# A change to a kernel

A Trainium2 kernel in Tile for eight cores. Each change is traced through the code before it is run; then its result is given, and at the end why.

## The inputs

From the reference program:

~~~python
kernel_name = 'mk_seq_preln_d1_jaxref_r8_4f601a'
_drawn_inputs = setup_float32
def setup_float32(seed: int=0):
    np.random.seed(seed)
    _w = jnp.asarray
    def _L0_attn_setup():
        import jax, jax.numpy as jnp
        import numpy as np
        DIM = 128
        B, T = (4, 512)
        CAP = 10.0
        EPS_N = 1e-06
        EPS_RMS = 1e-08
        def softcap(x, a=CAP):
            return a * jnp.tanh(x / a)
        key = jax.random.key(0)
        k1, k2 = jax.random.split(key)
        x = jax.random.normal(k1, (B, T, DIM), dtype=jnp.float32)
        W = jax.random.normal(k2, (DIM, 4 * DIM), dtype=jnp.float32) / np.sqrt(DIM)
        b = jnp.zeros((4 * DIM,), dtype=jnp.float32)
        input_bias = -jnp.ones((DIM,), dtype=jnp.float32)
        scale = jnp.ones((DIM,), dtype=jnp.float32)
        return {'x': x, 'W': W, 'b': b, 'input_bias': input_bias, 'scale': scale}
    _L0_attn_in = _L0_attn_setup()
    def _L0_ffn_setup():
        import jax, jax.numpy as jnp
        import numpy as np
        B, S, D, H, E, K, F = (1, 128, 128, 16, 8, 2, 512)
        def layernorm(x, g, b, eps=1e-05):
            m = x.mean(-1, keepdims=True)
            v = ((x - m) ** 2).mean(-1, keepdims=True)
            return (x - m) * jax.lax.rsqrt(v + eps) * g + b
        key = jax.random.key(0)
        ks = jax.random.split(key, 8)
        n = lambda k, shape, sc: jax.random.normal(k, shape, dtype=jnp.float32) * sc
        return {'x': n(ks[0], (B, S, D), 1.0), 'w_qkv': n(ks[1], (D, 3 * D), D ** (-0.5)), 'w_o': n(ks[2], (D, D), D ** (-0.5)), 'g1': jnp.ones((D,), jnp.float32), 'b1': jnp.zeros((D,), jnp.float32), 'wg': n(ks[3], (D, E), D ** (-0.5)), 'w1': n(ks[4], (E, D, F), D ** (-0.5)), 'bb1': jnp.zeros((E, F), jnp.float32), 'w2': n(ks[5], (E, F, D), F ** (-0.5)), 'bb2': jnp.zeros((E, D), jnp.float32), 'g2': jnp.ones((D,), jnp.float32), 'b2': jnp.zeros((D,), jnp.float32)}
    _L0_ffn_in = _L0_ffn_setup()
    _d = {'L0_attn_x': _L0_attn_in['x'], 'L0_attn_W': _L0_attn_in['W'], 'L0_attn_b': _L0_attn_in['b'], 'L0_attn_input_bias': _L0_attn_in['input_bias'], 'L0_attn_scale': _L0_attn_in['scale'], 'L0_ffn_w_qkv': _L0_ffn_in['w_qkv'], 'L0_ffn_w_o': _L0_ffn_in['w_o'], 'L0_ffn_g1': _L0_ffn_in['g1'], 'L0_ffn_b1': _L0_ffn_in['b1'], 'L0_ffn_wg': _L0_ffn_in['wg'], 'L0_ffn_w1': _L0_ffn_in['w1'], 'L0_ffn_bb1': _L0_ffn_in['bb1'], 'L0_ffn_w2': _L0_ffn_in['w2'], 'L0_ffn_bb2': _L0_ffn_in['bb2'], 'L0_ffn_g2': _L0_ffn_in['g2'], 'L0_ffn_b2': _L0_ffn_in['b2']}
    _x0 = _d['L0_attn_x']
    _d['L0_attn_x'] = jax.random.normal(jax.random.fold_in(jax.random.key(0), 1), (32, 256, 128), dtype=_x0.dtype)
    del _x0
    return _d
def setup_float32(seed=0):
    import zlib
    import numpy as np
    out = dict(_drawn_inputs(seed))
    spreads = {'L0_attn_b': (0.0, 0.1),
     'L0_attn_input_bias': (-1.0, 0.6),
     'L0_attn_scale': (1.0, 0.2),
     'L0_ffn_g1': (1.0, 0.2),
     'L0_ffn_b1': (0.0, 0.1),
     'L0_ffn_bb1': (0.0, 0.427),
     'L0_ffn_bb2': (0.0, 0.301),
     'L0_ffn_g2': (1.0, 0.2),
     'L0_ffn_b2': (0.0, 0.1)}
    factors = {}
    for name, (base, spread) in spreads.items():
        noise = np.random.default_rng([zlib.crc32(name.encode()), seed]).standard_normal(out[name].shape)
        drawn = base * np.exp(spread * noise) if base else spread * noise
        out[name] = jnp.asarray(drawn.astype(out[name].dtype))
    for name, factor in factors.items():
        out[name] = (out[name] * factor).astype(out[name].dtype)
    return out
def setup_inputs():
    return {k: jnp.asarray(v).astype(jnp.bfloat16) for k, v in setup_float32(0).items()}
~~~

## The kernel

This version passes the check below.

~~~python
import contextlib
from concourse import bass, mybir
from concourse.libnrt import PhysicalAddress, get_dma_mask_from_physical, logical_to_physical_core_id
from concourse.masks import make_identity
BF = mybir.dt.bfloat16
F32 = mybir.dt.float32
I32 = mybir.dt.int32
U32 = mybir.dt.uint32
ACT = mybir.ActivationFunctionType
OP = mybir.AluOpType
AX = mybir.AxisListType
LO, HI = 1e-30, 1e30
def input_shard_spec():
    return {"L0_attn_x": (("core_a", "core_b", "hbm"), None, None)}
def kernel(tc, ins, outs):
    nc = tc.nc
    x_d = ins["L0_attn_x"]
    out_d = outs[0]
    NB, S, D, E = 4, 256, 128, 8
    V, G, A, P, SY = nc.vector, nc.gpsimd, nc.scalar, nc.tensor, nc.sync
    def after(later, earlier):
        tc.add_manual_dep(later.ins, earlier.ins.name,
                          mybir.DependencyInfo(mybir.DependencyClass.NoSync, mybir.DependencyReason.DATA), reason="table order")
    es = contextlib.ExitStack()
    with es:
        cst = es.enter_context(tc.sbuf_pool(name="cst", bufs=1))
        wk = es.enter_context(tc.sbuf_pool(name="wk", bufs=2))
        per = es.enter_context(tc.sbuf_pool(name="per", bufs=1))
        front = es.enter_context(contextlib.ExitStack())
        front.enter_context(tc.block(name="front", schedule_with_timeline_sim=True))
        load_a = A.preload_act_table_set("natural_log_exp_and_others")
        x_n = per.tile([128, 8, D], BF, name="x_n")
        SY.dma_start(out=x_n[:, 0:2], in_=x_d[0].rearrange("(t p) d -> p t d", p=128))
        SY.dma_start(out=x_n[:, 2:4], in_=x_d[1].rearrange("(t p) d -> p t d", p=128))
        W = cst.tile([128, 512], BF, name="W")
        SY.dma_start(out=W[:], in_=ins["L0_attn_W"][:, :])
        SY.dma_start(out=x_n[:, 4:8], in_=x_d[2:4].rearrange("b (t p) d -> p (b t) d", p=128))
        rA = cst.tile([32, 128], BF, name="rA")
        G.memset(rA[:], 0.0)
        rB = cst.tile([64, 128], BF, name="rB")
        SY.dma_start(out=rA[1:5, :], in_=ins["L0_attn_b"][:].rearrange("(g d) -> g d", d=128))
        SY.dma_start(out=rA[0:1, :], in_=ins["L0_attn_input_bias"][:].unsqueeze(0))
        G.memset(rB[:], 0.0)
        SY.dma_start(out=rB[0:1, :], in_=ins["L0_attn_scale"][:].unsqueeze(0))
        SY.dma_start(out=rB[1:2, :], in_=ins["L0_ffn_g1"][:].unsqueeze(0))
        SY.dma_start(out=rB[2:3, :], in_=ins["L0_ffn_b1"][:].unsqueeze(0))
        SY.dma_start(out=rB[32:64, :], in_=ins["L0_ffn_bb1"][:, :].rearrange("e (c p) -> (e c) p", p=128))
        x_sb = per.tile([128, 8, D], BF, name="x_sb")
        SY.dma_start(out=x_sb[:].rearrange("p (b t) d -> p b (t d)", t=2), in_=x_d[:].rearrange("b (p t) d -> p b (t d)", t=2))
        wqkv = cst.tile([128, 384], BF, name="wqkv")
        SY.dma_start(out=wqkv[:], in_=ins["L0_ffn_w_qkv"][:, :])
        wo = cst.tile([128, 128], BF, name="wo")
        SY.dma_start(out=wo[:], in_=ins["L0_ffn_w_o"][:, :])
        wg = cst.tile([128, E], BF, name="wg")
        SY.dma_start(out=wg[:], in_=ins["L0_ffn_wg"][:, :])
        w1 = cst.tile([128, E, 512], BF, name="w1")
        w2 = cst.tile([128, E, 4, 128], BF, name="w2")
        for q in range(2):
            SY.dma_start(out=w1[:, 4 * q:4 * q + 4], in_=ins["L0_ffn_w1"][4 * q:4 * q + 4].rearrange("e d f -> d e f"))
            SY.dma_start(out=w2[:, 4 * q:4 * q + 4], in_=ins["L0_ffn_w2"][4 * q:4 * q + 4].rearrange("e (c f) d -> f e c d", f=128))
        bb2 = cst.tile([E, 128], BF, name="bb2")
        SY.dma_start(out=bb2[:], in_=ins["L0_ffn_bb2"][:, :])
        g2 = cst.tile([128, 128], BF, name="g2")
        SY.dma_start(out=g2[:], in_=ins["L0_ffn_g2"][:].partition_broadcast(128))
        b2 = cst.tile([128, 128], BF, name="b2")
        SY.dma_start(out=b2[:], in_=ins["L0_ffn_b2"][:].partition_broadcast(128))
        ident = cst.tile([128, 128], BF, name="ident")
        make_identity(nc, ident[:])
        mhalf = cst.tile([128, 8], F32, name="mhalf")
        G.memset(mhalf[:], -0.5)
        ebase = cst.tile([128, 4], F32, name="ebase")
        G.memset(ebase[:], 2.718281828459045)
        iota8 = cst.tile([128, E], I32, name="iota8")
        G.iota(iota8[:], pattern=[[1, E]], base=0, channel_multiplier=0)
        io8 = cst.tile([128, E], F32, name="io8")
        G.tensor_copy(out=io8[:], in_=iota8[:])
        ones1 = cst.tile([128, 1], BF, name="ones1")
        V.memset(ones1[:], 1.0)
        eps5 = cst.tile([128, 1], F32, name="eps5")
        V.memset(eps5[:], 1e-5)
        eps8 = cst.tile([128, 1], F32, name="eps8")
        V.memset(eps8[:], 1e-8)
        v9 = per.tile([128, 8, 16, 9], BF, name="v9")
        G.memset(v9[:], 1.0)
        hs = cst.tile([128, 2, 4], F32, name="hs")
        hm = cst.tile([128, 2, 4, 256], BF, name="hm")
        x1 = per.tile([128, 8, D], F32, name="x1")
        xn2 = per.tile([128, 8, D], BF, name="xn2")
        hT = per.tile([128, NB * S], BF, name="hT")
        wgt = per.tile([128, 8, E], F32, name="wgt")
        oN = per.tile([128, 8, D], BF, name="oN")
        acc = per.tile([128, 8, D], F32, name="acc")
        pcB = cst.tile([128, 64], F32, name="pcB")
        gb = cst.tile([128, 4], F32, name="gb")
        dscale = cst.tile([128, 128], BF, name="dscale")
        rd_all = per.tile([128, NB, 2, 16], F32, name="rd_all")
        GRP = ((0, 2), (2, 1), (3, 1))
        mine = [per.tile([128, 2 * n, D], BF, name="mine%d" % i) for i, (_, n) in enumerate(GRP)]
        every = [per.tile([128, 8, n, 2 * D], BF, name="every%d" % i) for i, (_, n) in enumerate(GRP)]
        ps = es.enter_context(tc.psum_pool(name="ps", bufs=2))
        ps1 = es.enter_context(tc.psum_pool(name="ps1", bufs=1))
        gates, lnx, last_g = [], [], [None]
        def stats(src, nm, aft=None):
            n = len(src)
            st = wk.tile([128, n, 6], F32, name=nm + "st")
            mv = wk.tile([128, n, 2], F32, name=nm + "mv")
            for t in range(n):
                i = V.bn_stats(out=st[:, t], in_=src[t])
                if aft is not None:
                    after(i, aft)
            for t in range(n):
                V.bn_aggr(out=mv[:, t], in_=st[:, t])
            return mv
        def rstd_pool(mv, nm):
            n = mv.shape[1]
            rs = wk.tile([128, n], F32, name=nm + "rs")
            ve = wk.tile([128, n], F32, name=nm + "ve")
            G.tensor_scalar(out=ve[:], in0=mv[:, :, 1], scalar1=1e-5, scalar2=1.0, op0=OP.add, op1=OP.mult)
            G.tensor_tensor(out=rs[:], in0=ve[:], in1=mhalf[:, 0:n], op=OP.pow)
            return rs
        def pow_act(src, power, eps, nm, scale=1.0, shape=(128, 2)):
            l = wk.tile(list(shape), F32, name=nm + "l")
            o = wk.tile(list(shape), F32, name=nm + "o")
            if eps is None:
                i = A.activation(out=l[:], in_=src, func=ACT.Ln, scale=scale)
            else:
                i = A.activation(out=l[:], in_=src, func=ACT.Ln, scale=scale, bias=eps[:, 0:1])
            j = A.activation(out=o[:], in_=l[:], func=ACT.Exp, scale=power)
            lnx.append((i, j))
            return o
        def col(ap, i):
            return ap[:, bass.ds(i, 1)].rearrange("p a d -> p (a d)")
        def unperm(ap):
            return ap.rearrange("d (t p) -> d p t", t=2)
        def tok(ap, t):
            return ap.rearrange("d (p t) -> d p t", t=2)[:, :, t]
        sg, h_v = {}, {}
        def ln1(b, mv, rs):
            xn = wk.tile([128, 2, D], BF, name="xn")
            for t in range(2):
                V.tensor_scalar(out=xn[:, t], in0=x_n[:, 2 * b + t], scalar1=mv[:, t, 0:1], scalar2=rs[:, t:t + 1], op0=OP.subtract, op1=OP.mult)
            xp = ps.tile([128, 256], BF, name="xp", tag="pa")
            for t in range(2):
                P.transpose(out=xp[:, t * 128:(t + 1) * 128], in_=xn[:, t], identity=ident[:])
            xnT = wk.tile([128, 256], BF, name="xnT")
            ev = V.tensor_copy(out=xnT[:], in_=xp[:])
            gA = ps.tile([128, 2, 256], F32, name="gA", tag="sc")
            gB = ps1.tile([128, 2, 256], F32, name="gB", tag=("nd", "pb")[b % 2])
            gp = {0: gA[:, 0], 1: gA[:, 1], 3: gB[:, 0], 2: gB[:, 1]}
            for g in (0, 1, 3, 2):
                P.matmul(gp[g], lhsT=W[:, g * 128:(g + 1) * 128], rhs=xnT[:], start=True, stop=True)
            r = []
            for g, s in ((0, 0.1), (1, 0.5), (3, 1.0), (2, 0.5)):
                o = wk.tile([128, 256], F32, name="g%d" % g, bufs=4)
                gates.append(A.activation(out=o[:], in_=gp[g], func=ACT.Tanh, scale=s, bias=gb[:, g:g + 1]))
                r.append(o)
                if g == 0:
                    Ei = wk.tile([128, 256], F32, name="Ei", bufs=4)
                    gates.append(A.activation(out=Ei[:], in_=o[:], func=ACT.Exp, scale=10.0))
                    r.append(Ei)
                elif g == 1:
                    F = wk.tile([128, 256], F32, name="F", bufs=4)
                    V.tensor_scalar(out=F[:], in0=o[:], scalar1=-0.5, scalar2=0.5, op0=OP.mult, op1=OP.add)
                    r.append(F)
            sg[b] = r
            return ev
        km_all = per.tile([128, NB, 4, 256], BF, name="km_all")
        qm_all = per.tile([128, NB, 4, 256], BF, name="qm_all")
        xT_all = per.tile([128, NB, 256], BF, name="xT_all")
        def pre_s(b):
            ti, Ei, tf, F, tz, to = sg[b]
            ET = wk.tile([128, 256], F32, name="ET", bufs=4)
            G.tensor_tensor(out=ET[:], in0=Ei[:], in1=tz[:], op=OP.mult)
            Mx = wk.tile([128, 256], F32, name="Mx")
            Nn = wk.tile([128, 256], F32, name="Nn", bufs=4)
            Cc = wk.tile([128, 256], F32, name="Cc")
            Co = wk.tile([128, 256], F32, name="Co", bufs=4)
            i0 = V.tensor_tensor_scan(out=Mx[:], data0=F[:], data1=Ei[:], initial=1.0, op0=OP.mult, op1=OP.max)
            i1 = V.tensor_tensor_scan(out=Nn[:], data0=F[:], data1=Ei[:], initial=0.0, op0=OP.mult, op1=OP.add)
            V.scalar_tensor_tensor(out=Nn[:], in0=Mx[:], scalar=1e-6, in1=Nn[:], op0=OP.mult, op1=OP.add)
            i2 = V.tensor_tensor_scan(out=Cc[:], data0=F[:], data1=ET[:], initial=0.0, op0=OP.mult, op1=OP.add)
            if b > 0:
                for i in (i0, i1, i2):
                    after(i, gate_v[min(b, 2)])
                og = wk.tile([128, 256], F32, name="og")
                A.activation(out=og[:], in_=to[:], func=ACT.Copy, scale=0.5, bias=0.5)
                G.tensor_tensor(out=Co[:], in0=og[:], in1=Cc[:], op=OP.mult)
                sg[b] += [Nn, Co]
                return
            V.scalar_tensor_tensor(out=Co[:], in0=to[:], scalar=1.0, in1=Cc[:], op0=OP.add, op1=OP.mult)
            rec = wk.tile([128, 256], F32, name="rec0", bufs=1)
            h = wk.tile([128, 256], BF, name="h")
            for q in range(2):
                z = slice(q * 128, (q + 1) * 128)
                V.reciprocal(out=rec[:, z], in_=Nn[:, z])
            for q in range(2):
                z = slice(q * 128, (q + 1) * 128)
                gate_v[1] = V.scalar_tensor_tensor(out=h[:, z], in0=Co[:, z], scalar=0.5, in1=rec[:, z], op0=OP.mult, op1=OP.mult)
            sg[b].append(h)
        gate_v = {}
        def pre_h(b):
            if b == 0:
                h = sg[b][-1]
            else:
                Nn, Co = sg[b][-2:]
                h = wk.tile([128, 256], BF, name="h")
                rec = pow_act(Nn[:], -1.0, None, "rn", shape=(128, 256))
                V.tensor_tensor(out=h[:], in0=Co[:], in1=rec[:], op=OP.mult)
            yield
            sq = wk.tile([128, 256], BF, name="sq")
            if b == 1:
                A.activation(out=sq[:], in_=h[:], func=ACT.Square)
            else:
                V.tensor_tensor(out=sq[:], in0=h[:], in1=h[:], op=OP.mult)
            hp = ps1.tile([128, 2, 136], F32, name="hp", tag="pb")
            for t in range(2):
                P.matmul(hp[:, t, 0:128], lhsT=tok(h[:], t), rhs=dscale[:], start=True, stop=True)
            for t in range(2):
                P.matmul(hp[:, t, 128:129], lhsT=tok(sq[:], t), rhs=ones1[:], start=True, stop=True)
            yield
            rinv = pow_act(hp[:, :, 128], -0.5, eps8, "ri", scale=1.0 / 128)
            for t in range(2):
                V.scalar_tensor_tensor(out=x1[:, 2 * b + t], in0=hp[:, t, 0:128], scalar=rinv[:, t:t + 1], in1=x_sb[:, 2 * b + t], op0=OP.mult, op1=OP.add)
        def pre_b(b):
            mv = stats([x1[:, 2 * b + t] for t in range(2)], "l2")
            rs = pow_act(mv[:, :, 1], -0.5, eps5, "l2r")
            for t in range(2):
                V.tensor_scalar(out=xn2[:, 2 * b + t], in0=x1[:, 2 * b + t], scalar1=mv[:, t, 0:1], scalar2=rs[:, t:t + 1], op0=OP.subtract, op1=OP.mult)
            yield
            xp2 = ps.tile([128, 256], BF, name="xp2", tag="pa")
            for t in range(2):
                P.transpose(out=xp2[:, t * 128:(t + 1) * 128], in_=xn2[:, 2 * b + t], identity=ident[:])
            xn2T = xT_all[:, b]
            V.tensor_copy(out=xn2T.rearrange("d (p t) -> d p t", t=2), in_=unperm(xp2[:]))
            qp = ps.tile([128, 256], F32, name="qp", tag="pa")
            kp = ps.tile([128, 256], F32, name="kp", tag="pa")
            for g, o in enumerate((qp, kp)):
                P.matmul(o[:], lhsT=wqkv[:, g * 128:(g + 1) * 128], rhs=xn2T, start=True, stop=True)
            vp = (ps1 if b == 0 else ps).tile([128, 2, 128], F32, name="vp", tag="nd" if b == 0 else "pa")
            for t in range(2):
                P.matmul(vp[:, t], lhsT=xn2T[:, t * 128:(t + 1) * 128], rhs=wqkv[:, 256:384], start=True, stop=True)
            qT = wk.tile([128, 256], BF, name="qT")
            V.tensor_copy(out=qT[:], in_=qp[:])
            for z in range(2):
                m = slice(2 * z, 2 * z + 2)
                i = V.tensor_tensor(out=qm_all[:, b, m], in0=hm[:, 0, m], in1=qT[:].unsqueeze(1).to_broadcast([128, 2, 256]), op=OP.mult)
            vo, vi = v9[:, 2 * b:2 * b + 2, :, 0:8], vp[:].rearrange("p t (h i) -> p t h i", i=8)
            if b == 0:
                gate_v[2] = i
                for j in range(4):
                    A.activation(out=km_all[:, b, j], in_=kp[:], func=ACT.Copy, scale=hs[:, 1, j:j + 1])
                    if j == 0:
                        A.activation(out=vo, in_=vi, func=ACT.Copy)
            else:
                kT = wk.tile([128, 256], BF, name="kT")
                A.activation(out=kT[:], in_=kp[:], func=ACT.Copy)
                V.tensor_tensor(out=km_all[:, b], in0=hm[:, 1], in1=kT[:].unsqueeze(1).to_broadcast([128, 4, 256]), op=OP.mult)
                yield
                V.tensor_copy(out=vo, in_=vi)
            yield
        def norm_o(o, rd, nd):
            V.reciprocal(out=rd, in_=nd[:, :, :, 8])
            V.tensor_tensor(out=o.rearrange("p t (h i) -> p t h i", i=8), in0=nd[:, :, :, 0:8],
                            in1=rd.unsqueeze(3).to_broadcast([128, 2, 16, 8]), op=OP.mult)
        def av(b, nd, hd, first, blocks):
            for lhsT, kt, qt in blocks:
                P.matmul(nd[:, qt, hd], lhsT=lhsT, rhs=v9[:, 2 * b + kt, hd], start=first, stop=False, skip_group_check=True)
                first = False
        def attn(b):
            qv, km = qm_all[:, b].rearrange("p m (t q) -> p t m q", t=2), km_all[:, b]
            nd = ps1.tile([128, 2, 16, 9], F32, name="nd")
            prev = None
            for u in range(9):
                if u < 8:
                    j, m = u // 2, 2 * (u % 2)
                    sc = ps.tile([128, 8, 128], F32, name="sc", tag="sc")
                    P.matmul(sc[:, 0:4], lhsT=km[:, j, 0:128], rhs=qv[:, :, m:m + 2], start=True, stop=True)
                    P.matmul(sc[:, 4:6], lhsT=km[:, j, 128:256], rhs=qv[:, 1, m:m + 2], start=True, stop=True)
                    pr = wk.tile([128, 3, 2, 128], BF, name="pr", bufs=6)
                    A.activation(out=pr[:], in_=sc[:, 0:6].rearrange("p (c h) q -> p c h q", h=2), func=ACT.Exp, scale=8 ** -0.5)
                    dv = pr[:, 0:3:2]
                    G.affine_select(out=dv, in_=dv, pattern=[[0, 2], [0, 2], [1, 128]], compare_op=OP.is_ge, fill=0.0, base=0, channel_multiplier=-1)
                    yield
                if u > 0:
                    for j in range(2):
                        av(b, nd, 2 * u - 2 + j, u == 1 and j == 0, ((prev[:, 0, j], 0, 0), (prev[:, 1, j], 0, 1), (prev[:, 2, j], 1, 1)))
                prev = pr
            norm_o(oN[:, 2 * b:2 * b + 2], rd_all[:, b], nd)
            yield
        def attn_exact(b):
            with tc.For_i(0, 4, 1) as m:
                nd = ps1.tile([128, 2, 4, 9], F32, name="nd")
                qx = wk.tile([128, 256], BF, name="qx", bufs=1)
                V.tensor_copy(out=qx[:].unsqueeze(1), in_=qm_all[:].rearrange("p b m q -> p (b m) q")[:, bass.ds(4 * b + m, 1)])
                kx = wk.tile([128, 4, 256], BF, name="kx", bufs=1)
                V.tensor_copy(out=kx[:].unsqueeze(1), in_=km_all[:, bass.ds(b, 1)])
                vx = wk.tile([128, 2, 4, 9], BF, name="vx", bufs=1)
                for j in range(4):
                    V.tensor_copy(out=vx[:, :, j], in_=v9[:, bass.ds(2 * b, 2)].rearrange("p t h i -> p t (h i)")[:, :, bass.ds(36 * j + 9 * m, 9)])
                for j in range(4):
                    for qt in range(2):
                        n = 128 * (qt + 1)
                        sc = ps.tile([128, 2, 512], F32, name="scx", tag="sc")
                        P.matmul(sc[:, 0, 0:n], lhsT=qx[:, qt * 128:qt * 128 + 128], rhs=kx[:, j, 0:n], start=True, stop=True)
                        sx = wk.tile([128, 256], F32, name="sx")
                        V.tensor_scalar_mul(sx[:, 0:n], sc[:, 0, 0:n], 8 ** -0.5)
                        G.affine_select(out=sx[:, 0:n], in_=sx[:, 0:n], pattern=[[-1, n]], compare_op=OP.is_ge, fill=-3.0e38, base=128 * qt, channel_multiplier=1)
                        nm = wk.tile([128, 1], F32, name="nm")
                        V.tensor_reduce(out=nm[:], in_=sx[:, 0:n], axis=AX.X, op=OP.max, negate=True)
                        px = wk.tile([128, 256], BF, name="px")
                        A.activation(out=px[:, 0:n], in_=sx[:, 0:n], func=ACT.Exp, bias=nm[:, 0:1])
                        tp = ps.tile([128, 256], BF, name="tp", tag="pa")
                        for kt in range(qt + 1):
                            P.transpose(out=tp[:, kt * 128:(kt + 1) * 128], in_=px[:, kt * 128:(kt + 1) * 128], identity=ident[:])
                        pt = wk.tile([128, 256], BF, name="ptx")
                        V.tensor_copy(out=pt[:, 0:n], in_=tp[:, 0:n])
                        for kt in range(qt + 1):
                            P.matmul(nd[:, qt, j], lhsT=pt[:, kt * 128:(kt + 1) * 128], rhs=vx[:, kt, j],
                                     start=(j == 0 and qt == 0), stop=False, skip_group_check=True)
                rdx = wk.tile([128, 2, 4], F32, name="rdx")
                V.reciprocal(out=rdx[:], in_=nd[:, :, :, 8])
                ox = wk.tile([128, 2, 4, 8], BF, name="ox")
                V.tensor_tensor(out=ox[:], in0=nd[:, :, :, 0:8], in1=rdx[:].unsqueeze(3).to_broadcast([128, 2, 4, 8]), op=OP.mult)
                for j in range(4):
                    V.tensor_copy(out=oN[:, bass.ds(2 * b, 2), bass.ds(32 * j + 8 * m, 8)], in_=ox[:, :, j])
        def post(b, tag="pb"):
            tp = ps1.tile([128, 256], BF, name="otp", tag=tag)
            for t in range(2):
                P.transpose(out=tp[:, t * 128:(t + 1) * 128], in_=col(oN, 2 * b + t), identity=ident[:])
            oT = wk.tile([128, 256], BF, name="oT")
            V.tensor_copy(out=oT[:], in_=tp[:])
            wp = ps1.tile([128, 2, 128], F32, name="wp", tag=tag)
            for t in range(2):
                P.matmul(wp[:, t], lhsT=tok(col(xT_all, b), t), rhs=ident[:], start=True, stop=False)
                P.matmul(wp[:, t], lhsT=tok(oT[:], t), rhs=wo[:], start=False, stop=True)
            yield
            mv = stats([wp[:, t] for t in range(2)], "l3")
            rs = rstd_pool(mv, "l3")
            zz = wk.tile([128, 2, D], BF, name="zz")
            for t in range(2):
                V.tensor_scalar(out=zz[:, t], in0=wp[:, t], scalar1=mv[:, t, 0:1], scalar2=rs[:, t:t + 1], op0=OP.subtract, op1=OP.mult)
            yield
            zp = ps1.tile([128, 256], BF, name="zp", tag=tag)
            for t in range(2):
                P.transpose(out=zp[:, t * 128:(t + 1) * 128], in_=zz[:, t], identity=ident[:])
            V.tensor_scalar(out=hT[:, bass.ds(b * 256, 256)], in0=zp[:], scalar1=pcB[:, 1:2], scalar2=pcB[:, 2:3], op0=OP.mult, op1=OP.add)
            yield
        def route(q, pool=None, tag="pb"):
            pool = pool or ps1
            lp = pool.tile([128, 4, E], F32, name="lp", tag=tag)
            for t in range(4):
                P.matmul(lp[:, t], lhsT=hT[:, bass.ds(q * 512 + t * 128, 128)], rhs=wg[:], start=True, stop=True)
            lg = wk.tile([128, 4, E], F32, name="lg")
            V.tensor_copy(out=lg[:], in_=lp[:])
            mx = wk.tile([128, 4, 8], F32, name="mx")
            ix = wk.tile([128, 4, 8], U32, name="ix")
            for t in range(4):
                V.max(out=mx[:, t], in_=lg[:, t])
            for t in range(4):
                V.max_index(out=ix[:, t], in_max=mx[:, t], in_values=lg[:, t])
            df = wk.tile([128, 4], F32, name="df")
            V.tensor_tensor(out=df[:], in0=mx[:, :, 1], in1=mx[:, :, 0], op=OP.subtract)
            ex = wk.tile([128, 4], F32, name="ex")
            G.tensor_tensor(out=ex[:], in0=ebase[:], in1=df[:], op=OP.pow)
            fx = wk.tile([128, 4, 2], F32, name="fx")
            V.tensor_copy(out=fx[:], in_=ix[:, :, 0:2])
            m1 = wk.tile([128, 4, E], F32, name="m1")
            m2 = wk.tile([128, 4, E], F32, name="m2")
            wv = wk.tile([128, 4, 2], F32, name="wv")
            iob = io8[:].unsqueeze(1).to_broadcast([128, 4, E])
            V.tensor_tensor(out=m1[:], in0=iob, in1=fx[:, :, 0:1].to_broadcast([128, 4, E]), op=OP.is_equal)
            V.tensor_tensor(out=m2[:], in0=iob, in1=fx[:, :, 1:2].to_broadcast([128, 4, E]), op=OP.is_equal)
            yield
            V.tensor_scalar_add(wv[:, :, 0], ex[:], 1.0)
            V.reciprocal(out=wv[:, :, 0], in_=wv[:, :, 0])
            V.tensor_tensor(out=wv[:, :, 1], in0=ex[:], in1=wv[:, :, 0], op=OP.mult)
            V.tensor_tensor(out=m1[:], in0=m1[:], in1=wv[:, :, 0:1].to_broadcast([128, 4, E]), op=OP.mult)
            V.tensor_tensor(out=m2[:], in0=m2[:], in1=wv[:, :, 1:2].to_broadcast([128, 4, E]), op=OP.mult)
            V.tensor_tensor(out=wgt[:, bass.ds(4 * q, 4)], in0=m1[:], in1=m2[:], op=OP.add)
            wbb = wk.tile([128, 4, E], BF, name="wbb")
            V.tensor_tensor(out=wbb[:], in0=m1[:], in1=m2[:], op=OP.add)
            wtp = pool.tile([E, 512], BF, name="wtp", tag=tag)
            for t in range(4):
                P.transpose(out=wtp[:, t * 128:(t + 1) * 128], in_=wbb[:, t], identity=ident[:])
            wgtT = wk.tile([E, 512], BF, name="wgtT")
            V.tensor_copy(out=wgtT[:], in_=wtp[:])
            yield
            ini = pool.tile([128, 4, 128], F32, name="ini", tag=tag)
            for t in range(4):
                P.matmul(ini[:, t], lhsT=hT[:, bass.ds(q * 512 + t * 128, 128)], rhs=ident[:], start=(t == 0), stop=False, skip_group_check=True)
            for t in range(4):
                P.matmul(ini[:, t], lhsT=wgtT[:, t * 128:(t + 1) * 128], rhs=bb2[:], start=False, stop=(t == 3), skip_group_check=True)
            V.tensor_copy(out=acc[:, bass.ds(4 * q, 4)], in_=ini[:])
            yield
        def moe(units):
            steps, k = [], 0
            for (t0, n, e) in units:
                for c in range(4):
                    steps.append((t0, n, e, c))
            h1s, yps = {}, {}
            def down(i):
                t0, n, e, c = steps[i]
                if c == 0:
                    ys = []
                    for g in range(0, n, 4):
                        tag = ytags[0]
                        ytags.append(ytags.pop(0))
                        pool = ps if tag == "pa" else ps1
                        ys.append(pool.tile([128, 4, 128], F32, name="yp", tag=tag))
                    yps[i // 4] = ys
                ys, h1 = yps[i // 4], h1s[i // 4]
                for t in range(n):
                    P.matmul(ys[t // 4][:, t % 4], lhsT=h1[:, c, t * 128:(t + 1) * 128], rhs=w2[:, e, c], start=(c == 0 and t % 4 == 0), stop=(c == 3), skip_group_check=True)
                if c == 3:
                    for t in range(n):
                        V.scalar_tensor_tensor(out=acc[:, t0 + t], in0=ys[t // 4][:, t % 4], scalar=wgt[:, t0 + t, e:e + 1], in1=acc[:, t0 + t], op0=OP.mult, op1=OP.add)
            LAG = 2
            hq = None
            for i, (t0, n, e, c) in enumerate(steps):
                w = n * 128
                per_bank = 1024 // w if w < 1024 else 1
                if c == 0:
                    h1s[i // 4] = wk.tile([128, 4, w], BF, name="h1_%d" % w, bufs=2 if w == 1024 else 3)
                o = (c % per_bank) * w
                if o == 0:
                    hq = ps.tile([128, 1024], F32, name="hq", tag="sc")
                    for k in range(per_bank):
                        for z in range(0, w, 512):
                            zz = min(512, w - z)
                            P.matmul(hq[:, k * w + z:k * w + z + zz], lhsT=w1[:, e, (c + k) * 128:(c + k + 1) * 128], rhs=hT[:, t0 * 128 + z:t0 * 128 + z + zz], start=True, stop=True)
                last_g[0] = A.activation(out=h1s[i // 4][:, c], in_=hq[:, o:o + w], func=ACT.Gelu_apprx_tanh, bias=pcB[:, 32 + 4 * e + c:33 + 4 * e + c])
                if i >= LAG:
                    down(i - LAG)
                if c == 3:
                    yield
            for i in range(len(steps) - LAG, len(steps)):
                down(i)
            yield
        def expert_again(e):
            w1e = wk.tile([128, 512], BF, name="w1e", bufs=1)
            V.tensor_copy(out=w1e[:].unsqueeze(1), in_=w1[:, bass.ds(e, 1)])
            w2e = wk.tile([128, 4, 128], BF, name="w2e", bufs=1)
            V.tensor_copy(out=w2e[:].unsqueeze(1), in_=w2[:, bass.ds(e, 1)])
            be = wk.tile([128, 4], F32, name="be", bufs=1)
            V.tensor_copy(out=be[:], in_=pcB[:, bass.ds(4 * e + 32, 4)])
            we = wk.tile([128, 4, 1], F32, name="we", bufs=1)
            V.tensor_copy(out=we[:], in_=wgt[:, 0:4, bass.ds(e, 1)])
            h1 = wk.tile([128, 4, 512], BF, name="h1_512", bufs=3)
            yp = ps.tile([128, 4, 128], F32, name="yp", tag="pa")
            for c in range(4):
                hq = ps.tile([128, 1024], F32, name="hq", tag="sc")
                P.matmul(hq[:, 0:512], lhsT=w1e[:, c * 128:(c + 1) * 128], rhs=hT[:, 0:512], start=True, stop=True)
                A.activation(out=h1[:, c], in_=hq[:, 0:512], func=ACT.Gelu_apprx_tanh, bias=be[:, c:c + 1])
                for t in range(4):
                    P.matmul(yp[:, t], lhsT=h1[:, c, t * 128:(t + 1) * 128], rhs=w2e[:, c], start=(c == 0 and t == 0), stop=(c == 3), skip_group_check=True)
            for t in range(4):
                V.scalar_tensor_tensor(out=acc[:, t], in0=yp[:, t], scalar=we[:, t], in1=acc[:, t], op0=OP.mult, op1=OP.add)
        def fin(g, last=False):
            b0, nb = GRP[g]
            ts = range(2 * b0, 2 * (b0 + nb))
            mv = stats([acc[:, t] for t in ts], "l4%d" % len(ts))
            if last:
                rs = pow_act(mv[:, :, 1], -0.5, eps5, "l4r", shape=(128, len(ts)))
            else:
                rs = rstd_pool(mv, "l4%d" % len(ts))
            u = wk.tile([128, len(ts), D], F32, name="u%d" % len(ts))
            for i, t in enumerate(ts):
                V.scalar_tensor_tensor(out=u[:, i], in0=acc[:, t], scalar=mv[:, i, 0:1], in1=g2[:], op0=OP.subtract, op1=OP.mult)
            for i, t in enumerate(ts):
                V.scalar_tensor_tensor(out=mine[g][:, i], in0=u[:, i], scalar=rs[:, i:i + 1], in1=x1[:, t], op0=OP.mult, op1=OP.add)
        def send(cc, g):
            sem = cc.sems[g]
            for arm in tc.SwitchCoreId([mybir.EngineType.Pool]):
                rank, node = arm.logical % 8, arm.node_id_4
                phys = [logical_to_physical_core_id(arm.logical - rank + r, node) for r in range(8)]
                dst = PhysicalAddress.from_phys(phys[0], node_id=node)
                masks = [get_dma_mask_from_physical(p_, phys[0]) for p_ in phys]
                cc.remote_dma(every[g][:, rank], mine[g][:].rearrange("p (b t) d -> p b (t d)", t=2),
                              remote_sem=sem, pid=dst.pnc, routing_id=dst.rid, dma_engine_mask=masks[rank])
                if rank == 0:
                    cc.wait_inc(sem, sum(bin(m).count("1") for m in masks), acquire=[every[g][:]])
        def store(g):
            b0, nb = GRP[g]
            for i in range(nb):
                SY.dma_start(out=out_d.rearrange("(r b) (p t) d -> b p r (t d)", b=4, t=2)[b0 + i], in_=every[g][:, :, i])
        def inter(main, *sides):
            sides = [s for s in sides if s is not None]
            for _ in main:
                for s in sides:
                    next(s, None)
            for s in sides:
                for _ in s:
                    pass
        def run(*gs):
            for g in gs:
                for _ in g:
                    pass
        def chain(*gs):
            for g in gs:
                yield from g
        mv0 = stats([x_n[:, t] for t in range(2)], "l1a")
        rs0 = pow_act(mv0[:, :, 1], -0.5, eps5, "l1a")
        mvs = {1: stats([x_n[:, 2 + t] for t in range(2)], "l11")}
        rss = {1: pow_act(mvs[1][:, :, 1], -0.5, eps5, "l1b")}
        load_s = A.preload_act_table_set("exp_and_others")
        for i, j in lnx:
            after(i, load_a)
            after(load_s, j)
        pt = ps.tile([128, 32], BF, name="pt", tag="pa")
        P.transpose(out=pt[:], in_=rA[:], identity=ident[0:32, 0:32])
        pcA = cst.tile([128, 8], F32, name="pcA")
        V.tensor_copy(out=pcA[:], in_=pt[:, 0:8])
        V.tensor_scalar(out=gb[:, 0:1], in0=pcA[:, 0:1], scalar1=pcA[:, 1:2], scalar2=0.1, op0=OP.add, op1=OP.mult)
        V.tensor_scalar_mul(gb[:, 1:3], pcA[:, 2:4], 0.5)
        V.tensor_copy(out=gb[:, 3:4], in_=pcA[:, 4:5])
        ln1(0, mv0, rs0)
        for b in range(2, 4):
            mvs[b] = stats([x_n[:, 2 * b + t] for t in range(2)], "l1%d" % b)
            rss[b] = rstd_pool(mvs[b], "l1%d" % b)
        for b in range(1, 4):
            ln1(b, mvs[b], rss[b])
        pre_s(0)
        pt2 = ps.tile([128, 64], BF, name="pt2", tag="pa")
        P.transpose(out=pt2[:], in_=rB[:], identity=ident[0:64, 0:64])
        V.tensor_copy(out=pcB[:], in_=pt2[:])
        V.tensor_scalar_mul(dscale[:], ident[:], pcB[:, 0:1])
        run(pre_h(0))
        for g_ in gates:
            after(g_, load_s)
        load6 = A.preload_act_table_set("natural_log_exp_and_others")
        for g_ in gates:
            after(load6, g_)
        V.tensor_reduce(out=hs[:, 0], in_=ident[:].rearrange("p (j m i) -> p m j i", j=4, m=4, i=8), axis=AX.XY, op=OP.add)
        V.tensor_reduce(out=hs[:, 1], in_=ident[:].rearrange("p (j i) -> p j i", j=4), axis=AX.X, op=OP.add)
        for i in range(2):
            V.tensor_copy(out=hm[:, i], in_=hs[:, i].unsqueeze(2).to_broadcast([128, 4, 256]))
        n_ = len(lnx)
        run(pre_b(0))
        pre_s(1)
        run(pre_h(1), pre_b(1))
        pre_s(2)
        run(pre_h(2))
        pre_s(3)
        run(attn(0))
        run(pre_b(2), pre_h(3))
        inter(attn(1), post(0))
        run(pre_b(3))
        inter(attn(2), chain(post(1), route(0, ps, "pa")))
        inter(attn(3), post(2))
        for i, j in lnx[n_:]:
            after(i, load6)
        EH = 4
        ytags = ["pa"]
        ok = wk.tile([128, 2], F32, name="ok")
        okb = wk.tile([128, 2], BF, name="okb")
        fp = ps.tile([1, 2], F32, name="fp", tag="pa")
        for i, bs in enumerate((range(0, 3), range(3, 4))):
            lim = wk.tile([128, 2], F32, name="lim")
            r_ = rd_all[:, bs[0]:bs[-1] + 1]
            V.tensor_reduce(out=lim[:, 0:1], in_=r_, axis=AX.XYZ, op=OP.max)
            V.tensor_reduce(out=lim[:, 1:2], in_=r_, axis=AX.XYZ, op=OP.min)
            V.tensor_scalar(out=ok[:, i:i + 1], in0=lim[:, 1:2], scalar1=LO, scalar2=1.0, op0=OP.is_ge, op1=OP.mult)
            V.scalar_tensor_tensor(out=okb[:, i:i + 1], in0=lim[:, 0:1], scalar=HI, in1=ok[:, i:i + 1], op0=OP.is_le, op1=OP.mult)
        P.matmul(fp[:], lhsT=ones1[:], rhs=okb[:], start=True, stop=True)
        flag = wk.tile([1, 1], I32, name="flag")
        fsb = wk.tile([1, 2], F32, name="fsb")
        V.tensor_copy(out=fsb[:], in_=fp[:])
        V.tensor_tensor(out=flag[:], in0=fsb[:, 0:1], in1=fsb[:, 1:2], op=OP.add)
        run(post(3, "nd"))
        run(moe([(0, 4, e) for e in range(EH)]))
        front.close()
        safe = nc.values_load(flag[0:1, 0:1], min_val=0, max_val=256)
        with tc.If(safe < 256):
            with tc.For_i(0, NB, 1) as b:
                attn_exact(b)
                run(post(b))
            run(route(0))
            with tc.For_i(0, EH, 1) as e:
                expert_again(e)
            A.preload_act_table_set("gelu_apprx_tanh_and_others")
        ytags[:] = ["pa", "nd", "pa", "pb"]
        W0 = E
        half1 = [e for e in range(E) if not EH <= e < W0]
        with tc.block(name="wide", schedule_with_timeline_sim=True):
            run(route(1))
            for t_ in every:
                G.memset(t_[:], 0.0)
            for q in range(2):
                G.tensor_tensor(out=x1[:, 4 * q:4 * q + 4], in0=x1[:, 4 * q:4 * q + 4], in1=b2[:].unsqueeze(1).to_broadcast([128, 4, 128]), op=OP.add)
            run(moe([(0, 8, e) for e in range(EH, W0)] + [(0, 4, e) for e in range(W0, E)]))
            fin(0)
        with tc.collective(replica_groups=[list(range(8))], shared_outs=[t_[:] for t_ in every], sems=3) as cc:
            send(cc, 0)
            store(0)
            run(moe([(4, 4, e) for e in half1[:-1]] + [(4, 2, half1[-1]), (6, 2, half1[-1])]))
            load_f = A.preload_act_table_set("natural_log_exp_and_others")
            after(load_f, last_g[0])
            fin(1)
            send(cc, 1)
            store(1)
            fin(2, last=True)
            after(lnx[-1][0], load_f)
            send(cc, 2)
            store(2)
~~~

## The check

Each version is built for the chip and then run in the instruction-level simulator with its race detector on. The run must end, and the outputs must be finite and agree with the reference within bounds. A version can fail by a data race, a semaphore race, a deadlock, NaN or inf, wrong values, a read of memory that it has not written, or a refusal by the build. The simulator fills memory that was never written with NaN and refuses most reads of bytes that still belong to an earlier tile. Tile gives a tile its slot at its first write; tiles of one tag take their slots in the order in which the code first writes them, while other ready work may be reordered; a deadlock over slots is found when the kernel is built. The race detector takes semaphore waits and drains, with what follows from them, as order. Queue order serves between TensorE's matmuls and transposes, except in the row-tile case below; on another engine it does not order a compute instruction's write after an earlier compute instruction's read, whatever the distance. It also counts as data races, when nothing orders them, two engines on one PSUM bank and 32-partition quadrant, reads included; two matmuls from different row tiles of one tiling mode into one bank and quadrant; and two Pool instructions in which different Q7 cores both read or both write the same 16 partitions, the cores being counted from each operand's start partition. A wait on an engine's compute instruction covers its earlier compute instructions. Most reads of SBUF or PSUM bytes last written under another tensor's name are refused, padding included.

## Change 1, to the kernel above

~~~diff
--- before.py
+++ after.py
@@ -300,10 +300,10 @@
                 for j in range(4):
                     for qt in range(2):
                         n = 128 * (qt + 1)
-                        sc = ps.tile([128, 2, 512], F32, name="scx", tag="sc")
-                        P.matmul(sc[:, 0, 0:n], lhsT=qx[:, qt * 128:qt * 128 + 128], rhs=kx[:, j, 0:n], start=True, stop=True)
+                        sc = ps.tile([128, 256], F32, name="scx", tag="pa")
+                        P.matmul(sc[:, 0:n], lhsT=qx[:, qt * 128:qt * 128 + 128], rhs=kx[:, j, 0:n], start=True, stop=True)
                         sx = wk.tile([128, 256], F32, name="sx")
-                        V.tensor_scalar_mul(sx[:, 0:n], sc[:, 0, 0:n], 8 ** -0.5)
+                        V.tensor_scalar_mul(sx[:, 0:n], sc[:, 0:n], 8 ** -0.5)
                         G.affine_select(out=sx[:, 0:n], in_=sx[:, 0:n], pattern=[[-1, n]], compare_op=OP.is_ge, fill=-3.0e38, base=128 * qt, channel_multiplier=1)
                         nm = wk.tile([128, 1], F32, name="nm")
                         V.tensor_reduce(out=nm[:], in_=sx[:, 0:n], axis=AX.X, op=OP.max, negate=True)
@@ -392,7 +392,7 @@
                 P.matmul(ini[:, t], lhsT=wgtT[:, t * 128:(t + 1) * 128], rhs=bb2[:], start=False, stop=(t == 3), skip_group_check=True)
             V.tensor_copy(out=acc[:, bass.ds(4 * q, 4)], in_=ini[:])
             yield
-        def moe(units):
+        def moe(units, pre=False):
             steps, k = [], 0
             for (t0, n, e) in units:
                 for c in range(4):
@@ -414,23 +414,39 @@
                 if c == 3:
                     for t in range(n):
                         V.scalar_tensor_tensor(out=acc[:, t0 + t], in0=ys[t // 4][:, t % 4], scalar=wgt[:, t0 + t, e:e + 1], in1=acc[:, t0 + t], op0=OP.mult, op1=OP.add)
-            LAG = 2
-            hq = None
+            slots = []
             for i, (t0, n, e, c) in enumerate(steps):
                 w = n * 128
-                per_bank = 1024 // w if w < 1024 else 1
-                if c == 0:
-                    h1s[i // 4] = wk.tile([128, 4, w], BF, name="h1_%d" % w, bufs=2 if w == 1024 else 3)
-                o = (c % per_bank) * w
-                if o == 0:
-                    hq = ps.tile([128, 1024], F32, name="hq", tag="sc")
-                    for k in range(per_bank):
-                        for z in range(0, w, 512):
-                            zz = min(512, w - z)
-                            P.matmul(hq[:, k * w + z:k * w + z + zz], lhsT=w1[:, e, (c + k) * 128:(c + k + 1) * 128], rhs=hT[:, t0 * 128 + z:t0 * 128 + z + zz], start=True, stop=True)
-                last_g[0] = A.activation(out=h1s[i // 4][:, c], in_=hq[:, o:o + w], func=ACT.Gelu_apprx_tanh, bias=pcB[:, 32 + 4 * e + c:33 + 4 * e + c])
-                if i >= LAG:
-                    down(i - LAG)
+                if (c * w) % 1024 == 0:
+                    slots.append((t0, w, e, c, max(1, 1024 // w)))
+            hqs = []
+            def up(again=None):
+                k = len(hqs) if again is None else again
+                if k == len(slots):
+                    return
+                t0, w, e, c, m = slots[k]
+                if again is None:
+                    hqs.append(ps.tile([128, 1024], F32, name="hq", tag="sc"))
+                for j in range(m):
+                    for z in range(0, w, 512):
+                        zz = min(512, w - z)
+                        P.matmul(hqs[k][:, j * w + z:j * w + z + zz], lhsT=w1[:, e, (c + j) * 128:(c + j + 1) * 128], rhs=hT[:, t0 * 128 + z:t0 * 128 + z + zz], start=True, stop=True)
+            if pre:
+                up()
+                yield up
+            LAG = 2
+            i = 0
+            for k, (t0, w, e, c0, m) in enumerate(slots):
+                while len(hqs) < min(k + 2, len(slots)):
+                    up()
+                for j in range(m):
+                    c = c0 + j
+                    if c == 0:
+                        h1s[i // 4] = wk.tile([128, 4, w], BF, name="h1_%d" % w, bufs=2 if w == 1024 else 3)
+                    last_g[0] = A.activation(out=h1s[i // 4][:, c], in_=hqs[k][:, j * w:(j + 1) * w], func=ACT.Gelu_apprx_tanh, bias=pcB[:, 32 + 4 * e + c:33 + 4 * e + c])
+                    if i >= LAG:
+                        down(i - LAG)
+                    i += 1
                 if c == 3:
                     yield
             for i in range(len(steps) - LAG, len(steps)):
@@ -448,7 +464,7 @@
             h1 = wk.tile([128, 4, 512], BF, name="h1_512", bufs=3)
             yp = ps.tile([128, 4, 128], F32, name="yp", tag="pa")
             for c in range(4):
-                hq = ps.tile([128, 1024], F32, name="hq", tag="sc")
+                hq = ps1.tile([128, 512], F32, name="hqx", tag="pb")
                 P.matmul(hq[:, 0:512], lhsT=w1e[:, c * 128:(c + 1) * 128], rhs=hT[:, 0:512], start=True, stop=True)
                 A.activation(out=h1[:, c], in_=hq[:, 0:512], func=ACT.Gelu_apprx_tanh, bias=be[:, c:c + 1])
                 for t in range(4):
@@ -567,9 +583,15 @@
         V.tensor_copy(out=fsb[:], in_=fp[:])
         V.tensor_tensor(out=flag[:], in0=fsb[:, 0:1], in1=fsb[:, 1:2], op=OP.add)
         run(post(3, "nd"))
-        run(moe([(0, 4, e) for e in range(EH)]))
+        half1 = range(EH)
+        wide = moe([(0, 8, e) for e in range(EH, E)] + [(4, 4, e) for e in half1[:-1]] + [(4, 2, half1[-1]), (6, 2, half1[-1])], True)
+        narrow = moe([(0, 4, e) for e in range(EH)])
+        for _ in range(EH - 1):
+            next(narrow)
+        safe = nc.values_load(flag[0:1, 0:1], min_val=0, max_val=256)
+        run(narrow)
+        again = next(wide)
         front.close()
-        safe = nc.values_load(flag[0:1, 0:1], min_val=0, max_val=256)
         with tc.If(safe < 256):
             with tc.For_i(0, NB, 1) as b:
                 attn_exact(b)
@@ -577,22 +599,25 @@
             run(route(0))
             with tc.For_i(0, EH, 1) as e:
                 expert_again(e)
+            again(0)
             A.preload_act_table_set("gelu_apprx_tanh_and_others")
         ytags[:] = ["pa", "nd", "pa", "pb"]
-        W0 = E
-        half1 = [e for e in range(E) if not EH <= e < W0]
         with tc.block(name="wide", schedule_with_timeline_sim=True):
-            run(route(1))
+            r1 = route(1)
+            next(wide)
+            run(r1)
+            for q in range(2):
+                G.tensor_tensor(out=x1[:, 4 * q:4 * q + 4], in0=x1[:, 4 * q:4 * q + 4], in1=b2[:].unsqueeze(1).to_broadcast([128, 4, 128]), op=OP.add)
             for t_ in every:
                 G.memset(t_[:], 0.0)
-            for q in range(2):
-                G.tensor_tensor(out=x1[:, 4 * q:4 * q + 4], in0=x1[:, 4 * q:4 * q + 4], in1=b2[:].unsqueeze(1).to_broadcast([128, 4, 128]), op=OP.add)
-            run(moe([(0, 8, e) for e in range(EH, W0)] + [(0, 4, e) for e in range(W0, E)]))
+            for _ in range(E - EH - 1):
+                next(wide)
+        with tc.collective(replica_groups=[list(range(8))], shared_outs=[t_[:] for t_ in every], sems=3) as cc:
+            next(wide)
             fin(0)
-        with tc.collective(replica_groups=[list(range(8))], shared_outs=[t_[:] for t_ in every], sems=3) as cc:
             send(cc, 0)
             store(0)
-            run(moe([(4, 4, e) for e in half1[:-1]] + [(4, 2, half1[-1]), (6, 2, half1[-1])]))
+            run(wide)
             load_f = A.preload_act_table_set("natural_log_exp_and_others")
             after(load_f, last_g[0])
             fin(1)
~~~

### Trace

1. The hunks in order.
 - `attn_exact`: `scx` moves from tag "sc" (two banks) to "pa", shape `[128, 256]` F32, with the index reduced to `sc[:, 0:n]`.
 - `moe`: gains `pre`, a `slots` list, `hqs` and `up`. Up matmuls run one slot ahead, and the first yield may return `up`.
 - `expert_again`: `hq` becomes `hqx` `[128, 512]` F32 in `ps1`, tag "pb".
 - Front: `half1`, `wide` and `narrow` are made here. `values_load` moves before the last narrow unit, and `again = next(wide)` runs before `front.close()`.
 - If body: `again(0)` is added.
 - Wide block: the first unit goes before `route(1)`, and the b2 additions go before the memsets.
 - Collective: one `next(wide)`, then `fin(0)`, now inside; later `run(wide)`.

2. Slot list by hand. At w=1024, `(c * w) % 1024 == 0` holds for c=0,1,2,3, so there are four slots with m=1. At w=512 it holds for c=0,2, m=2. At w=256 only for c=0, m=4. The inner loop therefore visits each (unit, c) once, and `i` advances in step with `steps`. Each unit's last slot ends with c=3, so `if c == 3: yield` still gives one yield per unit. `e` and `c` inside `up` and `down` are their own locals, so the generator's `i`, `k` and `c` are not disturbed.

3. Does running ahead demand three "sc" slots? `bufs=2`. At k=0, `while len(hqs) < min(k + 2, len(slots))` makes hqs[0] and hqs[1]. At k=1 it makes hqs[2], which needs hqs[0]'s slot; every Gelu reading hqs[0] was written in iteration 0. A middle trip, k=5, makes hqs[6] after hqs[4]'s reads. At the last k nothing is added. No reader of an old slot follows the new slot's first write, so no slot cycle arises.

4. Narrow: 4 units, 8 slots. Three `next` calls finish the loop part of units 0..2; `run(narrow)` does unit 3 and downs 14 and 15. All its hq reads precede `next(wide)`, which writes wide's hqs[0]. That matmul reads `w1[:, 4]` and hT columns 0..1023; post(0) through post(3) have written all of these. `ytags` is still `["pa"]` for narrow, and wide touches it only later, in `down`.

5. Can hqs[0] be stale when the If is taken? `post(b)` rewrites hT there. `again(0)` takes k=0, skips the append, and reissues both 512-column matmuls into hqs[0] with `start=True`, after the loops have written hT. Both writers are TensorE and neither accumulates; the Gelu that reads follows the If. With the If skipped, the front's hT stands and so does hqs[0].

6. PSUM inside the If. The total is "sc" 2×2 banks, "pa" 2, "nd" 1, "pb" 1: eight. hqs[0] holds one "sc" slot, and nothing in the body now asks for "sc". `scx` (1 KiB) and `tp` alternate on two "pa" slots, each read by VectorE before the next but one is written. `hqx` is 2048 bytes, exactly one bank; its Gelu read precedes the next c's write on "pb". `yp` has a "pa" slot of its own. post and route use "pb" in turn and finish first. No tile on pa, nd or pb is live on entry: narrow's yp tiles, fp and post(3)'s tiles have had their last reads. Each matmul output still fits one bank, the limit that the Trainium skill's PSUM page sets.

7. First unit before `route(1)`: does anything read `wgt[:, 4:8]` or `acc[:, 4:8]` too soon? Within that `next(wide)`, i=0..3 issue down(0) and down(1), matmuls into two yp tiles tagged "pa" and "nd". The accumulating `scalar_tensor_tensor` lives in down(3), issued at i=5, after `run(r1)`. route(1) writes acc and wgt rows 4..7 first. Its lp, wtp and ini use "pb", unheld by unit 0; unit 1 takes "pa" and "pb", after ini. Routing does not wait for unit 0 to release anything, so no circular wait.

8. Later tags: unit 2 pa,nd; unit 3 pa,pb; unit 4 pa; unit 5 nd; unit 6 pa; unit 7 pb; unit 8 pa. Unit 2's "pa" needs unit 0's, read in down(3); its "nd" likewise. Unit 4's "pa" is first written in down(16), after down(11) has read unit 2's. `h1_1024` has two slots: unit 2's first Gelu is at i=8, unit 0's last use is at i=5. `h1_512` and `h1_256` have three slots. No SBUF tile has been added.

9. Is acc complete for `fin(0)`? Yields consumed: the `up` yield, unit 0, then `E - EH - 1` = 3 more, through expert 7. That leaves down(14) and down(15) open. The collective's `next(wide)` runs unit 4 at i=16..19, issuing down(14)..down(17). down(15) adds expert 7 into all eight token tiles. `fin(0)` reads tiles 0..3, holding experts 0..3 from narrow and 4..7 from wide; down(16) and down(17) only write PSUM. Complete.

10. `run(wide)` then does experts 1 and 2 over tiles 4..7, expert 3 over 4..5 and 6..7, then the two trailing downs. Expert 0's down(18) and down(19) fall within it. `fin(1)` and `fin(2)` follow with all eight experts present. `half1` as a range slices and indexes as needed.

11. Tables. The last ACT set in front is gelu; the If ends by loading gelu again. `fin(0)` and `fin(1)` use `rstd_pool`, with no ACT function. `load_f` follows `last_g[0]`, which is the last unit's Gelu at that point.

12. Order on Pool: x1 gains b2 before any `fin` reads x1, and the If body does not touch x1. Every memset still precedes the collective, so remote writes cannot be overwritten by it.

13. `values_load` inside the front block: flag is written by VectorE before it, under one name, and not rewritten. The value is used by `tc.If` after the block closes. Does the block forbid this? Nothing printed says so; the read is a tracked access. Some uncertainty stays with the builder, as with hqs[16], h1 and yp living from the wide block into the collective; each is still an ordinary tile with tracked accessors.

14. Weighing. The riskiest new access is hqs[0], filled before the If and read after it; `again(0)` and the vacated "sc" tag close it. Next is `fin(0)` on acc, closed by down(15) at i=17. No fault has been found, so a pass is expected, the remaining doubt being the early register load and tiles held across blocks.

Verdict before the run: it passes the check (chance of passing: 80 in 100).

### Result

The version passed the check.

## Why change 1 passed

A near version deadlocked:

~~~text
concourse.bass_interp.DeadlockException: Deadlock detected!
Tile scx_1356 (needed by I-1322, BassTileLoopBlock from kernel.py::596) is waiting for a slot of tag 'sc' of pool 'ps' (bufs=2); only 1 of that tag's slots is held (by hq_1318), but this control-flow block can't start until as many are free as its body uses.
If the tiles on a line above must be live at the same time, raise bufs= for their tag or give some of them another tag.
Core 0 deadlocked waiting for tile slot scx_1356 (space=PSUM, bytes=524288, tag=Some("sc_ps_181")) in instruction I-1322
[cut]
~~~

From that version to this one:

~~~diff
--- before.py
+++ after.py
@@ -301,8 +301,8 @@
                     for qt in range(2):
                         n = 128 * (qt + 1)
-                        sc = ps.tile([128, 2, 512], F32, name="scx", tag="sc")
-                        P.matmul(sc[:, 0, 0:n], lhsT=qx[:, qt * 128:qt * 128 + 128], rhs=kx[:, j, 0:n], start=True, stop=True)
+                        sc = ps.tile([128, 256], F32, name="scx", tag="pa")
+                        P.matmul(sc[:, 0:n], lhsT=qx[:, qt * 128:qt * 128 + 128], rhs=kx[:, j, 0:n], start=True, stop=True)
                         sx = wk.tile([128, 256], F32, name="sx")
-                        V.tensor_scalar_mul(sx[:, 0:n], sc[:, 0, 0:n], 8 ** -0.5)
+                        V.tensor_scalar_mul(sx[:, 0:n], sc[:, 0:n], 8 ** -0.5)
                         G.affine_select(out=sx[:, 0:n], in_=sx[:, 0:n], pattern=[[-1, n]], compare_op=OP.is_ge, fill=-3.0e38, base=128 * qt, channel_multiplier=1)
                         nm = wk.tile([128, 1], F32, name="nm")
@@ -465,5 +465,5 @@
             yp = ps.tile([128, 4, 128], F32, name="yp", tag="pa")
             for c in range(4):
-                hq = ps.tile([128, 1024], F32, name="hq", tag="sc")
+                hq = ps1.tile([128, 512], F32, name="hqx", tag="pb")
                 P.matmul(hq[:, 0:512], lhsT=w1e[:, c * 128:(c + 1) * 128], rhs=hT[:, 0:512], start=True, stop=True)
                 A.activation(out=h1[:, c], in_=hq[:, 0:512], func=ACT.Gelu_apprx_tanh, bias=be[:, c:c + 1])
~~~

The risky spot is wide's `hqs[0]`. `again = next(wide)` fills it before the If, `again(0)` rewrites it inside, and a Gelu reads it in the wide block. It therefore holds one of the two "sc" slots of pool `ps` through the whole If and cannot be released earlier.

The deciding rule comes from the message: a control-flow block "can't start until as many are free as its body uses". In the near version `attn_exact` still took `scx` with `tag="sc"`, eight times per trip, so its loop needed both slots. `hq_1318` held one, and the build stopped; it is `hqs[0]`, the only hq tile with a read still to come when the If is reached. 524288 bytes is 128 partitions of two 2 KiB banks, the size of the old `scx`.

Here `scx` is on "pa", and the differing line in `expert_again` puts `hqx` on "pb". No line in the If body then asks for a new "sc" tile; `again(0)` reuses the held one. The tags the body does use are free on entry: narrow's `yp` tiles and `fp` on "pa", `post(3, "nd")`'s tiles and the earlier `post(2)`'s on "pb" have all had their last reads in front.

The kernel before the change kept `scx` and `hq` on "sc" safely because `run(moe([(0, 4, e) for e in range(EH)]))` ended before the If and left no hq live.

On a chip. No chip run of this version is shown, and a pass in the simulator leaves that open.

The trace in hindsight. Step 6 decided it: "nothing in the body now asks for "sc"", together with its check that no tile on pa, nd or pb is live on entry. It did not state the message's rule that a block can't start until as many slots are free as its body uses, here beside the one that `hqs[0]` already holds, but its two facts satisfy that rule. Recounts agree: eight banks; down(14) and down(15) open before the collective; down(15) issued at i=17; `hqs[16]` made at k=15. Step 13 left open the early `values_load` and the tiles held across blocks, where no printed line decides; the result settles both for the build and the simulator.

To carry over. When a change keeps a PSUM tile live across a `tc.If` or `tc.For_i`, count for each tag how many slots the body uses and check that so many are free at entry, beside the one held.
